# A change to a kernel

A Trainium2 kernel in raw Bass. Each change is traced through the code before it is run; then its result is given, and at the end why.

## The inputs

From the reference program:

~~~python
kernel_name = 'mk_conv_seq_d4_conv_nhwc96_r2_2deded'
~~~

The reference program's inputs, by name, type and shape:

~~~text
x: float32 [8, 64, 64, 48]
L0_conv_w_qkv: float32 [48, 144]
L0_conv_b_qkv: float32 [144]
L0_conv_w_ln: float32 [48, 48]
L0_conv_b_ln: float32 [48]
L0_conv_bn_gamma: float32 [48]
L0_conv_bn_beta: float32 [48]
L0_conv_bn_mean: float32 [48]
L0_conv_bn_var: float32 [48]
L0_conv_w1: float32 [1, 1, 96, 96]
L0_conv_b1: float32 [96]
L0_conv_w2: float32 [3, 3, 96, 96]
L0_conv_b2: float32 [96]
L0_conv_w3: float32 [1, 1, 96, 48]
L0_conv_b3: float32 [48]
L1_conv_dw_kernel: float32 [3, 3, 1, 48]
L1_conv_dw_bias: float32 [48]
L1_conv_pw_kernel: float32 [1, 1, 48, 48]
L1_conv_pw_bias: float32 [48]
L1_conv_gamma: float32 [48]
L1_conv_beta: float32 [48]
L1_conv_moving_mean: float32 [48]
L1_conv_moving_var: float32 [48]
L2_conv_Wr: float32 [48, 4]
L2_conv_br: float32 [4]
L2_conv_Wpw: float32 [4, 48, 192]
L2_conv_bpw: float32 [4, 192]
L2_conv_Wdw: float32 [4, 3, 3, 192]
L2_conv_bdw: float32 [4, 192]
L2_conv_Wpwl: float32 [4, 192, 48]
L2_conv_bpwl: float32 [4, 48]
L2_conv_g1: float32 [192]
L2_conv_b1: float32 [192]
L2_conv_m1: float32 [192]
L2_conv_v1: float32 [192]
L2_conv_g2: float32 [192]
L2_conv_b2: float32 [192]
L2_conv_m2: float32 [192]
L2_conv_v2: float32 [192]
L2_conv_g3: float32 [48]
L2_conv_b3: float32 [48]
L2_conv_m3: float32 [48]
L2_conv_v3: float32 [48]
L3_conv_dw_kernel: float32 [3, 3, 1, 48]
L3_conv_dw_bias: float32 [48]
L3_conv_pw_kernel: float32 [1, 1, 48, 48]
L3_conv_pw_bias: float32 [48]
L3_conv_gamma: float32 [48]
L3_conv_beta: float32 [48]
L3_conv_moving_mean: float32 [48]
L3_conv_moving_var: float32 [48]
~~~

## The kernel

This version passes the check below. Parts that the changes do not touch are left out, as marked.

~~~python
from contextlib import ExitStack
import concourse.bass as bass
from concourse import mybir
F32 = mybir.dt.float32
F32R = mybir.dt.float32r
ALU = mybir.AluOpType
ACT = mybir.ActivationFunctionType
AX = mybir.AxisListType
IMAGES, H, W, C = 8, 64, 64, 48
C2 = 2 * C
TOKENS = H * W
PAIRS = H // 2
HALF = TOKENS // 2
WQ = 4
RUN = W // WQ
EXPERTS = 4
M = 192
M1 = 128
M2 = M - M1
TAPS = 9
WP = W + 2
BANK = 512
CHUNKS = TOKENS // BANK
PCHUNKS = HALF // BANK
ROWS = BANK // W
Q_AT, X_AT, K_AT, TOK = 0, C, 2 * C, 3 * C + 1
SUMS = 2 * C + 1
BN_EPS = 1e-3
SLOPE = 0.2
L0, L1, L3, L2 = 0, 1, 2, 3
Z_VAR, Z_GAMMA, Z_MEAN, Z_BETA, Z_BLN, Z_B3, Z_B2 = range(7)
Z_ROWS = 7
T_VAR, T_GAMMA, T_MEAN, T_BETA = 0, 3, 6, 9
T_DWB1, T_PWB1, T_DWB3, T_PWB3 = 12, 13, 14, 15
T_S1, T_S3, T_BPWL = 16, 28, 40
T_ROWS = 44
U_VAR, U_GAMMA, U_MEAN, U_BETA, U_BPW, U_BDW, U_WDW = 0, 2, 4, 6, 8, 12, 16
U_ROWS = U_WDW + EXPERTS * TAPS
Y_DW, Y_DWB, Y_B1, Y_B3 = 0, 2 * TAPS, 2 * TAPS + 2, 2 * TAPS + 4
Y_ALL = Y_B3 + 1
E_BOTTOM, E_OTHER, E_ALL = M1, M1 + M2, M1 + 3 * M2
BEHIND = 128 - C2
APART = C2 - BEHIND
B_COPIES, WT_COPIES, X2_COPIES = 7, 16, 4
X_LOADS = 3 * WQ
Y1_BUFFERS = 3
class Ring:
    def __init__(self, banks, readers, first_free=False):
        assert len(readers) % 2 == 0
        self.banks, self.readers, self.first_free = banks, readers, first_free
    def bank(self, k):
        return self.banks[k % 2]
    def take(self, pe, image, k):
        sem, each, nth = self.readers[k - 2]
        if k >= 2:
            pe.wait_ge(sem, image * each + nth)
        elif not self.first_free and (not isinstance(image, int) or image > 0):
            pe.wait_ge(sem, image * each)
        return self.banks[k % 2]
class Chain:
    def __init__(self, sem, each):
        self.sem, self.each = sem, each
    def begin(self, engine, image):
        self.engine, self.image, self.k = engine, image, 0
    def __call__(self, instruction):
        instruction.then_inc(self.sem, 1)
        self.k += 1
        self.engine.wait_ge(self.sem, self.image * self.each + self.k)
    def end(self):
        assert self.k == self.each, self.k
def columns(ap, offset, dims):
    return bass.AP(ap.tensor, ap.offset + offset, [list(ap.ap[0])] + [list(d) for d in dims])
def twice(row_ap):
    (rs, rn), (es, en) = row_ap.ap
    return bass.AP(row_ap.tensor, row_ap.offset, [[rs, rn], [0, 2], [es, en]])
def conv_chain_kernel(nc, a, out):
    ctx = ExitStack()
    with ctx:
        def sb(name, shape, dt=F32):
            return ctx.enter_context(nc.sbuf_tensor(name, shape, dt))
        def sem(name):
            return ctx.enter_context(nc.semaphore(name))
        def row(name):
            return a[name].rearrange("(o n) -> o n", o=1)
# ... lines 85 to 121 left out
        y1 = sb("y1", [C2, Y1_BUFFERS, BANK])
        y1_parts = sb("y1_parts", [128, 2, H + 2, WP], F32R)
        y1_h, y1_l = (y1_parts[0:C2, part, :, :] for part in range(2))
# ... lines 125 to 141 left out
        def scratch(partitions, width):
            at = scratch_used[0]
            scratch_used[0] += width
            assert scratch_used[0] <= (H + 2) * WP
            return h1a_flat[0:partitions, at:at + width]
        tab0, tab96, tab192 = scratch(Z_ROWS, C2), scratch(T_ROWS, C2), scratch(U_ROWS, M)
        wqkv, wln, w1a, w1b = scratch(C + 1, 3 * C), scratch(C, C), scratch(C, C2), scratch(C2 + 1, C2)
# ... lines 149 to 153 left out
        wt_beside = {n: [ot[0:C2, (2 * k + part) * 3 * C2:(2 * k + part + 1) * 3 * C2].rearrange("p (k o) -> p k o", k=3)
                         for part in range(2)] for k, n in enumerate((L1, L3))}
        w2_f, wt_f = scratch(C2, TAPS * C2), scratch(C2, 6 * C2)
        banks = [ctx.enter_context(nc.psum_tensor(f"bank{n}", [128, BANK], F32)) for n in range(8)]
        norm_loaded = sem("norm_loaded")
        first_loaded, w2_loaded, loaded = sem("first_loaded"), sem("w2_loaded"), sem("loaded")
        wt_placed = sem("wt_placed")
        cleared, masks_ready = sem("cleared"), sem("masks_ready")
        prep_pe, prep_dve, prep_act = (sem(n) for n in ("prep_pe", "prep_dve", "prep_act"))
        x_loaded = sem("x_loaded")
        xt_done, qk_done, g_done, m2_done, xqt_done = (sem(n) for n in ("xt_done", "qk_done", "g_done", "m2_done", "xqt_done"))
        conv1_done, conv2_done, w3_done, l1_done = (sem(n) for n in ("conv1_done", "conv2_done", "w3_done", "l1_done"))
        rw_done, expand_done, project_done, l3_done, outt_done = (sem(n) for n in ("rw_done", "expand_done", "project_done", "l3_done", "outt_done"))
        xcm_ready, squared, q4_ready, root_q, root_k = (sem(n) for n in ("xcm_ready", "squared", "q4_ready", "root_q", "root_k"))
        norm_q, norm_k = sem("norm_q"), sem("norm_k")
        u_ready, q_scaled, k_scaled = sem("u_ready"), sem("q_scaled"), sem("k_scaled")
        gt_ready, w1_ready = sem("gt_ready"), sem("w1_ready")
        xq_ready, y1_linear, y1_max, y1h_ready, y1l_ready, y1l_last = (
            sem(n) for n in ("xq_ready", "y1_linear", "y1_max", "y1h_ready", "y1l_ready", "y1l_last"))
        y2_slope, y2_ready, v_ready, ah1_ready, al1_ready = (sem(n) for n in ("y2_slope", "y2_ready", "v_ready", "ah1_ready", "al1_ready"))
        b_copied = {n: (sem(f"b{n}_first_copied"), sem(f"b{n}_rest_copied")) for n in (L1, L3)}
        x2_ready, x2h_ready, x2l_ready, x2_copied = (sem(n) for n in ("x2_ready", "x2h_ready", "x2l_ready", "x2_copied"))
        mean_ready, rwz_ready, rw_ready = (sem(n) for n in ("mean_ready", "rwz_ready", "rw_ready"))
        tap1_ready = sem("tap1_ready")
        diag_ready, taps_done = sem("diag_ready"), sem("taps_done")
        h1b_ready, h1a_ready, h2_ready = (sem(n) for n in ("h1b_ready", "h1a_ready", "h2_ready"))
        v3_ready, ah3_ready, al3_ready = (sem(n) for n in ("v3_ready", "ah3_ready", "al3_ready"))
        sync_waits = sem("sync_waits")
        outc_ready, ot_ready, stored = sem("outc_ready"), sem("ot_ready"), sem("stored")
        attn_chain, attn2_chain = Chain(sem("attn_chain"), 5), Chain(sem("attn2_chain"), 2)
        weight_chain = Chain(sem("weight_chain"), 11)
        rk_ready, mean_sum, pc_ready = sem("rk_ready"), sem("mean_sum"), sem("pc_ready")
        project_weight_chain = Chain(sem("project_weight_chain"), 4)
        tap_step = sem("tap_step")
        A_XT, A_QK, A_G, A_M2, A_XQ = 0, 4, 12, 13, 14
        ring_a = Ring(banks[0:2], [(xcm_ready, 4, n + 1) for n in range(4)]
                      + [(squared, 16, 2 * n + 2) for n in range(8)]
                      + [(gt_ready, 2, 2), (w1_ready, 1, 1)]
                      + [(xq_ready, CHUNKS, n + 1) for n in range(CHUNKS)])
        B_W3, B_L1, B_RW, B_HALO, B_E = 0, 4, 8, 9, 10
        ring_b = Ring(banks[2:4], [(v_ready, PCHUNKS, n + 1) for n in range(PCHUNKS)]
                      + [(x2_ready, PCHUNKS, n + 1) for n in range(PCHUNKS)]
                      + [(rwz_ready, 1, 1), (h1b_ready, 6, 2)]
                      + [(h1b_ready, 6, n + 3) for n in range(4)] + [(h1a_ready, 8, n + 1) for n in range(8)])
        C_1, C_2 = 0, 8
        ring_c = Ring(banks[4:6], [(y1_linear, CHUNKS, n + 1) for n in range(CHUNKS)]
                      + [(y2_ready, CHUNKS, n + 1) for n in range(CHUNKS)])
        D_P, D_L3, D_OUT = 0, 4, 8
        ring_d = Ring(banks[6:8], [(ah3_ready, PCHUNKS, n + 1) for n in range(PCHUNKS)]
                      + [(outc_ready, PCHUNKS, n + 1) for n in range(PCHUNKS)]
                      + [(ot_ready, 4, n + 1) for n in range(4)], first_free=True)
        UNIT_ROWS = 2 * ROWS
        OTHER_UNITS = PAIRS // UNIT_ROWS
        UNITS = OTHER_UNITS + H // UNIT_ROWS
        FIRST_STEPS, PAIR_STEPS = 2 * TAPS, 2 * (TAPS - 1)
        TAP_STEPS = FIRST_STEPS + (UNITS - 2) // 2 * PAIR_STEPS
        BY_CONV1, BY_CONV2, BY_PROJECT = 0, CHUNKS, 2 * CHUNKS
        steps_at = (0, 1, 1, 1, 0, 1, 0, 0) + (8, 5, 5, 5, 5, 4, 4, 4) + (1, 1, 1, 3)
        assert sum(steps_at) == TAP_STEPS
        def unit(n):
            if n < OTHER_UNITS:
                r0 = n * UNIT_ROWS
                return h1b, dwb[:, r0:r0 + UNIT_ROWS, :], 1, r0
            r0 = (n - OTHER_UNITS) * UNIT_ROWS
            return h1a, dwa[:, r0:r0 + UNIT_ROWS, :], 0, r0
        def tap_input(n, t):
            src, _, _, r0 = unit(n)
            return src[:, r0 + t // 3:r0 + t // 3 + UNIT_ROWS, t % 3:t % 3 + W]
        def tap_of_step(s):
            if s < FIRST_STEPS:
                return s % 2, s // 2
            pair, rest = divmod(s - FIRST_STEPS, PAIR_STEPS)
            return 2 + 2 * pair + rest % 2, 1 + rest // 2
        def last_step(n):
            return FIRST_STEPS + n // 2 * PAIR_STEPS - 1 + n % 2
        def finished_at(place):
            done = sum(steps_at[:place])
            return [n for n in range(UNITS) if done < last_step(n) <= done + steps_at[place]]
        PE_UNITS = (2, 3)
        PE_CHUNKS = len(PE_UNITS) * UNIT_ROWS * W // BANK
        PE_BANKS = (0, 1, 4, 5)
        tap_diag = tok[:, :, :, :].rearrange("p b i c -> p (b i c)")[:, 0:TAPS * 128]
        loads, first_loads = [], []
        def load(dst, src):
            loads.append((dst, src))
        def both(table, r0, rows, src):
            return table[r0:r0 + rows, :].rearrange("r (a c) -> r a c", a=2), twice(src)
# ... lines 241 to 250 left out
        NORM_LOADS = 9
# ... lines 252 to 261 left out
        for r0, name in ((T_S1, "L1_conv_dw_kernel"), (T_S3, "L3_conv_dw_kernel")):
            dw = a[name].rearrange("h w o c -> h (w o) c")
            for g, (even, odd) in enumerate(((1, 2), (0, 1), (None, 0), (2, None))):
                for par, kh in enumerate((even, odd)):
                    if kh is not None:
                        load(tab96[r0 + 3 * g:r0 + 3 * g + 3, par * C:(par + 1) * C], dw[kh])
# ... lines 268 to 279 left out
        br_row = row("L2_conv_br")
        load(br[:, :], bass.AP(br_row.tensor, br_row.offset, [[0, 128], [1, EXPERTS]]))
        for r0, name in ((U_VAR, "L2_conv_v1"), (U_VAR + 1, "L2_conv_v2"), (U_GAMMA, "L2_conv_g1"),
                         (U_GAMMA + 1, "L2_conv_g2"), (U_MEAN, "L2_conv_m1"), (U_MEAN + 1, "L2_conv_m2"),
                         (U_BETA, "L2_conv_b1"), (U_BETA + 1, "L2_conv_b2")):
            load(tab192[r0:r0 + 1, :], row(name))
        for r0, rows, src in ((U_BPW, EXPERTS, a["L2_conv_bpw"]), (U_BDW, EXPERTS, a["L2_conv_bdw"]),
                              (U_WDW, EXPERTS * TAPS, a["L2_conv_Wdw"].rearrange("e h w m -> (e h w) m"))):
            load(tab192[r0:r0 + rows, :], src)
        cleared_tiles = [w1b, tab96, w3eo]
        def y1_tokens(k):
            return columns(y1[:, :, :], (k % Y1_BUFFERS) * BANK, [[WQ, PAIRS], [1, WQ], [128, 4]])
        def y1_view(tile, k):
            par, i0 = k // 4, 4 * (k % 4)
            return columns(tile[:, :, :], (1 + par) * WP + 1 + i0, [[2 * WP, PAIRS], [RUN, WQ], [1, 4]])
        def tokens(at, outer=()):
            return columns(tok[:, :, :, :], at, [*outer, [TOK, 2 * RUN], [1, C]])
        def token(par, i, at, n):
            return tok[:, par, i, at:at + n]
        def after(engine, semaphore, value):
            if not isinstance(value, int) or value > 0:
                engine.wait_ge(semaphore, value)
        marks = {}
        H1B_WRITES, H1A_WRITES = 6, 8
        POOL_CHUNKS = CHUNKS - 1
        BEFORE = -1
        expand_beside = {BEFORE: (0, 1), 7: (), 8: (9, 10, 11), **{k: (k + 2,) for k in range(7)}}
        block = ctx.enter_context(nc.Block())
        @block.vector
        def _(dve):
            for n, tile in enumerate(cleared_tiles):
                nc.vector.memset(tile[:], 0.0).then_inc(cleared, 1)
            steps = [0]
            def step(instruction, name=None):
                instruction.then_inc(prep_dve, 1)
                steps[0] += 1
                dve.wait_ge(prep_dve, steps[0])
                if name is not None:
                    marks[name] = steps[0]
# ... lines 319 to 328 left out
            def fold_norm(inv, shift, gamma, mean, beta):
                step(nc.vector.reciprocal(inv, inv))
                step(nc.vector.tensor_tensor(inv, inv, gamma, ALU.mult))
                step(nc.vector.tensor_tensor(shift, inv, mean, ALU.mult))
                step(nc.vector.tensor_tensor(shift, beta, shift, ALU.subtract))
# ... lines 334 to 375 left out
            def prepare_norms():
                dve.wait_ge(prep_pe, 10)
                step(nc.vector.tensor_copy(col96[:, :], banks[7][0:C2, 0:T_ROWS]))
                step(nc.vector.tensor_copy(colm[:, :, :], banks[6][:, 0:2 * 64].rearrange("p (c u) -> p c u", c=2)[:, :, 0:U_ROWS]), "columns")
                step(nc.vector.tensor_scalar_add(inv96[:, L1:], col96[:, T_VAR:T_VAR + 3], BN_EPS))
                step(nc.vector.tensor_scalar_add(invm[:, :, :], colm[:, :, U_VAR:U_VAR + 2], BN_EPS), "variances")
# ... lines 382 to 442 left out
            def norms_end(image):
                attn2_chain.begin(dve, image)
                dve.wait_ge(root_q, image + 1)
                attn2_chain(nc.vector.reciprocal(r[:, 0, :], s2[:, 0, :]))
                attn2_chain(nc.vector.tensor_tensor(r[:, 0, :], r[:, 0, :], u[:, 0, :], ALU.mult))
                q = tokens(Q_AT)
                nc.vector.tensor_tensor(q, q, columns(r[:, :, :], 0, [[1, 2 * RUN], [0, C]]), ALU.mult).then_inc(q_scaled, 1)
                attn2_chain.end()
            def sums_out(image):
                bank = ring_a.bank(A_G)
                dve.wait_ge(g_done, image + 1)
                nc.vector.tensor_copy(gt[:, :], bank[0:SUMS, 0:C]).then_inc(gt_ready, 1)
                nc.vector.tensor_tensor(gm[:, :], bank[0:SUMS, 0:C], gram_mask[:, :], ALU.mult).then_inc(gt_ready, 1)
            def conv1_weights(image):
                bank = ring_a.bank(A_M2)
                dve.wait_ge(m2_done, image + 1)
                nc.vector.tensor_scalar_max(rk[:, :], bank[0:C, C2:C2 + 1], 1e-12).then_inc(norm_k, 1)
                dve.wait_ge(root_k, image + 1)
                nc.vector.reciprocal(rk[:, :], rk[:, :]).then_inc(rk_ready, 1)
                dve.wait_ge(rk_ready, image + 1)
                nc.vector.tensor_scalar(w1_cur[0:C, :], bank[0:C, 0:C2], rk[:, 0:1], None, ALU.mult).then_inc(w1_ready, 1)
            def depthwise_at(image, place, steps=slice(None)):
                if image is not None:
                    done = sum(steps_at[:place])
                    chosen = range(done, done + steps_at[place])[steps]
                    depthwise(image, chosen.start, chosen.stop)
            def depthwise(image, s0, s1, skipped=0):
                for s in range(s0, s1):
# ... lines 471 to 476 left out
                    if n >= 2 and t == 1:
                        dve.wait_ge(tap1_ready, (UNITS - 2) * image + n - 1 - (len(PE_UNITS) if skipped else 0))
                    if t == 0:
                        nc.vector.tensor_scalar(dst, tap_input(n, 0), weight, dyn[:, Y_DWB + c:Y_DWB + c + 1],
                                                ALU.mult, ALU.add).then_inc(tap_step, 1)
                    else:
                        dve.wait_ge(tap_step, TAP_STEPS * image + s - 1 - skipped)
                        nc.vector.scalar_tensor_tensor(out=dst, in0=tap_input(n, t), scalar=weight,
                                                       in1=dst, op0=ALU.mult, op1=ALU.add).then_inc(tap_step, 1)
            def halo_out(f):
                bank = ring_b.bank(B_HALO)
                dve.wait_ge(expand_done, 13 * f + 1)
                for n, (half, r) in enumerate(((slice(0, M2), PAIRS + 1), (slice(M2, M1), 0))):
                    nc.vector.tensor_scalar(h1b[half, r, 1:W + 1], bank[half, n * W:(n + 1) * W],
                                            dyn[half, Y_B1 + 1:Y_B1 + 2], 0.0, ALU.add, ALU.max).then_inc(h1b_ready, 1)
            def h1b_rows(f, n):
                par, g = n % 2, n // 2
                r0 = 1 + 2 * ROWS * g + par
                dve.wait_ge(expand_done, 13 * f + n + 2)
                nc.vector.tensor_scalar(h1b[:, r0:r0 + 2 * ROWS - 1:2, 1:W + 1],
                                        ring_b.bank(B_E + n)[:, :].rearrange("p (j w) -> p j w", w=W),
                                        dyn[:, Y_B1 + 1:Y_B1 + 2], 0.0, ALU.add, ALU.max).then_inc(h1b_ready, 1)
            def conv1_out(image, f):
                if image is not None:
                    after(dve, l3_done, PCHUNKS * (image - 1))
                    after(dve, x2_copied, 16 * X2_COPIES * image)
                if f is not None:
                    halo_out(f)
                for k in range(BEFORE, CHUNKS + 1):
                    for n in expand_beside[k] if f is not None else ():
                        if n < 4:
                            h1b_rows(f, n)
                    if k < 1 or image is None:
                        continue
                    depthwise_at(f, BY_CONV1 + k - 1)
                    dve.wait_ge(y1_linear, CHUNKS * image + k)
                    buffer = (k - 1) % Y1_BUFFERS
                    nc.vector.scalar_tensor_tensor(out=y1[:, buffer, :], in0=y1[:, buffer, :], scalar=SLOPE,
                                                   in1=y1[:, buffer, :], op0=ALU.mult, op1=ALU.max).then_inc(y1_max, 1)
                if image is not None:
                    dve.wait_ge(y1h_ready, CHUNKS * image + CHUNKS)
                    nc.vector.tensor_tensor(y1_view(y1_l, CHUNKS - 1), y1_tokens(CHUNKS - 1),
                                            y1_view(y1_h, CHUNKS - 1).bitcast(F32), ALU.subtract).then_inc(y1l_last, 1)
            def conv2_out(f, back):
                for k in range(CHUNKS):
                    low = k // 2 - 1 if k >= 3 and k % 2 == 1 else None
                    if low is None:
                        depthwise_at(back, BY_CONV2 + k)
                    else:
                        depthwise_at(back, BY_CONV2 + k, steps=slice(0, 1))
                        l1_low_part(f, low)
                        depthwise_at(back, BY_CONV2 + k, steps=slice(1, None))
                    dve.wait_ge(y2_slope, CHUNKS * f + k + 1)
                    dst = y2[(k // 2) % 2][:, (k % 2) * BANK:(k % 2 + 1) * BANK]
                    nc.vector.scalar_tensor_tensor(out=dst, in0=ring_c.bank(C_2 + k)[0:C2, :],
                                                   scalar=col0[:, Z_B2:Z_B2 + 1], in1=dst,
                                                   op0=ALU.add, op1=ALU.max).then_inc(y2_ready, 1)
                    if k >= 2 and k % 2 == 0:
                        w3_out(f, k // 2 - 1)
            def w3_out(f, m):
                dve.wait_ge(w3_done, PCHUNKS * f + m + 1)
                if m >= 2:
                    dve.wait_ge(ah1_ready, PCHUNKS * f + m - 1)
                x_in = columns(xcm[0:C2, :], m * ROWS * WQ, [[1, ROWS * WQ], [128, RUN]])
                nc.vector.scalar_tensor_tensor(
                    out=v[:, m % 2, :].rearrange("p (a b) -> p a b", b=RUN),
                    in0=ring_b.bank(B_W3 + m)[0:C2, :].rearrange("p (a b) -> p a b", b=RUN),
                    scalar=col0[:, Z_B3:Z_B3 + 1], in1=x_in, op0=ALU.add, op1=ALU.add).then_inc(v_ready, 1)
            def l1_low_part(f, m):
                dve.wait_ge(ah1_ready, PCHUNKS * f + m + 1)
                low_part(a_h[L1], a_l[L1], v, m).then_inc(al1_ready, 1)
            def low_part(hi, lo, src, m):
                rows = slice(m * ROWS + 1, (m + 1) * ROWS + 1)
                return nc.vector.scalar_tensor_tensor(
                    out=lo[:, rows, 1:W + 1], in0=src[:, m % 2, :].rearrange("p (j w) -> p j w", w=W), scalar=0.0,
                    in1=hi[:, rows, 1:W + 1].bitcast(F32), op0=ALU.max, op1=ALU.subtract)
            def l3_low_part(b, m):
                dve.wait_ge(v3_ready, PCHUNKS * b + m + 1)
                dve.wait_ge(ah3_ready, PCHUNKS * b + m + 1)
                low_part(a_h[L3], a_l[L3], v, m).then_inc(al3_ready, 1)
            def x2_low_part(f, m):
                dve.wait_ge(x2h_ready, PCHUNKS * f + m + 1)
                rows = slice(m * ROWS, (m + 1) * ROWS)
                nc.vector.tensor_tensor(x2_l[:, rows, :], y1[:, m % 2, :].rearrange("p (j w) -> p j w", w=W),
                                        x2_h[:, rows, :].bitcast(F32), ALU.subtract).then_inc(x2l_ready, 1)
            def mean_out(f):
                dve.wait_ge(x2_ready, PCHUNKS * f + PCHUNKS)
                nc.vector.tensor_reduce(mean[:, :], msum[:, :], axis=AX.X, op=ALU.add).then_inc(mean_sum, 1)
                dve.wait_ge(mean_sum, f + 1)
                nc.vector.tensor_scalar(mean_b[:, :], ones[0:C2, :], mean[:, 0:1], 1.0 / TOKENS, ALU.mult, ALU.mult)\
                    .then_inc(mean_ready, 1)
            def route(f):
                dve.wait_ge(rw_done, f + 1)
                nc.vector.tensor_tensor(rwz[:, :], ring_b.bank(B_RW)[:, 0:EXPERTS], br[:, :], ALU.add).then_inc(rwz_ready, 1)
            def mix(chain, dst, src):
                chain(nc.vector.tensor_scalar(dst, src[:, 0, :], rw[0:dst.shape[0], 0:1], None, ALU.mult))
                for e in range(1, EXPERTS):
                    chain(nc.vector.scalar_tensor_tensor(out=dst, in0=src[:, e, :], scalar=rw[0:dst.shape[0], e:e + 1],
                                                         in1=dst, op0=ALU.mult, op1=ALU.add))
# ... lines 576 to 644 left out
        def wait(sp, semaphore, value):
            if not isinstance(value, int) or value > 0:
                sp.wait_ge(semaphore, value)
                sp.sem_inc(sync_waits, 1)
        def x_rows(image):
            return a["x"][image].rearrange("(j b) (q i) c -> b q j i c", b=2, q=WQ)
        def load_x(sp, image):
            src = x_rows(image)
            wait(sp, xqt_done, CHUNKS * image)
            for n in range(2 * WQ):
                par, q = n % 2, n // 2
                sp.dma_start(tok[q::WQ, par, :, X_AT:X_AT + C], src[par, q]).then_inc(x_loaded, 16)
            for q in range(WQ):
                sp.dma_start(tok[q::WQ, 1, :, Q_AT:Q_AT + C], src[0, q]).then_inc(x_loaded, 16)
        def copy_beside(sp, n, half):
            r0, rows = half * PAIRS // 2, PAIRS // 2
# ... lines 661 to 673 left out
        def copy_x2(sp, f):
            wait(sp, x2h_ready, PCHUNKS * f + PCHUNKS)
            wait(sp, x2l_ready, PCHUNKS * f + PCHUNKS)
            wait(sp, project_done, PCHUNKS * f)
            for par in range(2):
                for n, src in enumerate((x2_h, x2_l)):
                    sp.dma_start(x2[par][n * C:(n + 1) * C, :].bitcast(F32).rearrange("p (j w) -> p j w", w=W),
                                 src[par * C:(par + 1) * C, :, :].bitcast(F32)).then_inc(x2_copied, 16)
        def store(sp, image):
            wait(sp, ot_ready, 4 * image + 4)
            dst = out[image].rearrange("(j b) (q i) c -> q j b (i c)", b=2, q=WQ)
            for q in range(WQ):
                sp.dma_start(dst[q], ot[q::WQ, :].rearrange("p (b n) -> p b n", b=2)).then_inc(stored, 16)
        def beside_l1(sp, f):
            for half in range(2):
                chunks = 3 + half
                wait(sp, ah1_ready, PCHUNKS * f + chunks)
                wait(sp, al1_ready, PCHUNKS * f + chunks)
                wait(sp, conv2_done, CHUNKS * f + 3 + 2 * half)
                copy_beside(sp, L1, half)
        def beside_l3(sp, b, l1_images):
            for half in range(2):
                wait(sp, l1_done, PCHUNKS * l1_images - 2 + 2 * half)
                chunks = 3 + half
                wait(sp, ah3_ready, PCHUNKS * b + chunks)
                wait(sp, al3_ready, PCHUNKS * b + chunks)
                copy_beside(sp, L3, half)
        @block.sync
        def _(sp):
# ... lines 703 to 719 left out
            def iteration(f, attn, back):
                if attn is not None:
                    load_x(sp, attn)
                beside_l1(sp, f)
                if back is not None:
                    beside_l3(sp, back, f + 1)
                copy_x2(sp, f)
                if back is not None:
                    store(sp, back)
# ... lines 729 to 733 left out
            store(sp, IMAGES - 1)
            sp.wait_ge(stored, 16 * WQ * IMAGES)
        @block.gpsimd
        def _(pool):
            nc.gpsimd.memset(ident[:, :], 0.0).then_inc(masks_ready, 1)
            nc.gpsimd.memset(gram_mask[:, :], 0.0).then_inc(masks_ready, 1)
            pool.wait_ge(masks_ready, 2)
            nc.gpsimd.affine_select(out=ident[:, :], in_=ident[:, :], compare_op=ALU.not_equal, fill=1.0,
                                    base=0, pattern=[[-1, 128]], channel_multiplier=1).then_inc(masks_ready, 1)
            nc.gpsimd.affine_select(out=gram_mask[:, :], in_=gram_mask[:, :], compare_op=ALU.not_equal, fill=1.0,
                                    base=-C, pattern=[[-1, C]], channel_multiplier=1).then_inc(masks_ready, 1)
            def scale_k(image):
                pool.wait_ge(squared, 16 * image + 16)
                pool.wait_ge(u_ready, image + 1)
                k = tokens(K_AT)
                nc.gpsimd.tensor_tensor(k, k, columns(u[:, :, :], 2 * RUN, [[1, 2 * RUN], [0, C]]), ALU.mult).then_inc(k_scaled, 1)
            def split_y1(image):
                for k in range(POOL_CHUNKS):
                    pool.wait_ge(y1h_ready, CHUNKS * image + k + 1)
                    nc.gpsimd.tensor_tensor(y1_view(y1_l, k), y1_tokens(k), y1_view(y1_h, k).bitcast(F32),
                                            ALU.subtract).then_inc(y1l_ready, 1)
            scale_k(0)
            split_y1(0)
            with pool.Fori(1, IMAGES) as image:
                scale_k(image)
                split_y1(image)
        @block.tensor
        def _(pe):
            pe.wait_ge(norm_loaded, 16 * NORM_LOADS)
            pe.wait_ge(masks_ready, 4)
            nc.tensor.transpose(banks[0][0:C2, 0:Z_ROWS], tab0[:, :], ident[0:Z_ROWS, 0:Z_ROWS]).then_inc(prep_pe, 1)
            pe.wait_ge(prep_dve, marks["bn_fold"])
# ... lines 766 to 775 left out
            def prepare_columns():
                pe.wait_ge(loaded, 16 * len(loads))
                nc.tensor.transpose(banks[7][0:C2, 0:T_ROWS], tab96[:, :], ident[0:T_ROWS, 0:T_ROWS]).then_inc(prep_pe, 1)
                nc.tensor.transpose(banks[6][:, 0:U_ROWS], tab192[:, 0:M1], ident[0:U_ROWS, 0:U_ROWS]).then_inc(prep_pe, 1)
                for half in range(2):
                    nc.tensor.matmul(banks[6][half * M2:(half + 1) * M2, 64:64 + U_ROWS], tab192[:, M1:M],
                                     ident[0:U_ROWS, 0:U_ROWS], start=True, stop=True).then_inc(prep_pe, 1)
            def prepare_biases():
                pe.wait_ge(prep_dve, marks["columns"])
                for n, (layer, t) in enumerate(((L1, T_DWB1), (L3, T_DWB3))):
                    nc.tensor.matmul(banks[7][0:C2, 64 + n:65 + n], pw[layer][0:C, :], col96[0:C, t:t + 1],
                                     start=True, stop=True).then_inc(prep_pe, 1)
            def transpose_x(image, chunks):
                for n in chunks:
                    if n == 0:
                        pe.wait_ge(x_loaded, 16 * X_LOADS * (image + 1))
                    bank = ring_a.take(pe, image, A_XT + n)
                    for m in range(4):
                        i = 4 * n + m
                        last = nc.tensor.transpose(bank[0:C2, m * 128:(m + 1) * 128],
                                                   token(1, i, Q_AT, C2), ident[:, :])
                    last.then_inc(xt_done, 1)
            def attention_scores(image):
                for n in range(8):
                    bank = ring_a.take(pe, image, A_QK + n)
                    if n % 2 == 0:
                        pe.wait_ge(xcm_ready, 4 * image + n // 2 + 1)
                    for m in range(2):
                        i = 2 * n + m
                        last = nc.tensor.matmul(bank[:, m * 2 * C2:(m + 1) * 2 * C2], xcm[:, i * 128:(i + 1) * 128],
                                                qkw[:, :], start=True, stop=True)
                    last.then_inc(qk_done, 1)
            def attention_sums(image):
                bank = ring_a.take(pe, image, A_G)
                pe.wait_ge(k_scaled, image + 1)
                for par in range(2):
                    for i in range(RUN):
                        first, final = par == 0 and i == 0, par == 1 and i == RUN - 1
                        last = nc.tensor.matmul(bank[0:SUMS, 0:C], token(par, i, X_AT, SUMS), token(par, i, K_AT, C),
                                                start=first, stop=final)
                last.then_inc(g_done, 1)
            def attention_weights(image):
                bank = ring_a.take(pe, image, A_M2)
                pe.wait_ge(gt_ready, 2 * image + 2)
                nc.tensor.matmul(bank[0:C, 0:C2], gt[:, :], wva_aug[:, :], start=True, stop=True)
                nc.tensor.matmul(bank[0:C, C2:C2 + 1], gm[:, :], ones[0:SUMS, 0:1], start=True, stop=True).then_inc(m2_done, 1)
            def conv1(image, f):
                for k in range(BEFORE, CHUNKS + 1):
# ... lines 824 to 832 left out
                    if image is not None and k > 0:
                        if k == 1:
                            pe.wait_ge(w1_ready, image + 1)
                        bank = ring_c.take(pe, image, C_1 + k - 1)
                        pe.wait_ge(xq_ready, CHUNKS * image + k)
                        nc.tensor.matmul(bank[0:C2, :], w1_cur[:, :], xq[:, (k - 1) % 2, :], start=True, stop=True)\
                            .then_inc(conv1_done, 1)
                    for n in expand_beside[k] if f is not None else ():
                        expand(f, n)
            def conv2(image):
                for k in range(CHUNKS):
                    bank = ring_c.take(pe, image, C_2 + k)
                    for n, (wgt, src) in enumerate(((w2_h, y1_h), (w2_l, y1_h), (w2_h, y1_l))):
                        if k == 0 and n == 0:
                            pe.wait_ge(y1h_ready, CHUNKS * image + CHUNKS)
                        if k == 0 and n == 2:
                            pe.wait_ge(y1l_ready, POOL_CHUNKS * image + POOL_CHUNKS)
                            pe.wait_ge(y1l_last, image + 1)
                        for t in range(TAPS):
                            rows, cols = slice(k * ROWS + t // 3, k * ROWS + t // 3 + ROWS), slice(t % 3, t % 3 + W)
# ... lines 853 to 857 left out
            def w3(image, m):
                bank = ring_b.take(pe, image, B_W3 + m)
                pe.wait_ge(y2_ready, CHUNKS * image + 2 * m + 2)
                rows = y2[m % 2].rearrange("p (j b w) -> p j b w", b=2, w=W)
                for par in range(2):
                    last = nc.tensor.matmul(bank[0:C2, :], w3eo[:, par, :], rows[:, :, par, :], start=par == 0, stop=par == 1)
                last.then_inc(w3_done, 1)
# ... lines 865 to 878 left out
            def routing(image):
                bank = ring_b.take(pe, image, B_RW)
                pe.wait_ge(mean_ready, image + 1)
                nc.tensor.matmul(bank[:, 0:EXPERTS], mean_b[:, :], wr[:, :], start=True, stop=True).then_inc(rw_done, 1)
            def expand_rows(out_ap, at, par, rows, start, stop):
                src = x2[par][:, rows.start * W:rows.stop * W]
                nc.tensor.matmul(out_ap, ew_h[:, at:at + M1], src, start=start, stop=False)
                return nc.tensor.matmul(out_ap, ew_l[:, at:at + M1], src, start=False, stop=stop)
            def expand_halo(image):
                pe.wait_ge(weight_chain.sem, weight_chain.each * (image + 1))
                pe.wait_ge(x2_copied, 16 * X2_COPIES * (image + 1))
                bank = ring_b.take(pe, image, B_HALO)
                half = PAIRS // 2
                expand_rows(bank[:, 0:W], E_OTHER, 0, slice(half, half + 1), True, True)
                expand_rows(bank[:, W:2 * W], E_BOTTOM, 1, slice(half - 1, half), True, True).then_inc(expand_done, 1)
            def expand(image, n):
                bank = ring_b.take(pe, image, B_E + n)
                par, g = n % 2, (n if n < 4 else n - 4) // 2
                parts = (((E_OTHER, g), (E_BOTTOM, g + 2)) if n < 4 else ((0, g),))
                for part, (at, g) in enumerate(parts):
                    last = expand_rows(bank[:, :], at, par, slice(g * ROWS, (g + 1) * ROWS), part == 0, part == len(parts) - 1)
                last.then_inc(expand_done, 1)
            def last_taps(image):
                pe.wait_ge(diag_ready, TAPS)
                for n, b in enumerate(PE_BANKS):
                    pe.wait_ge(h1a_ready, H1A_WRITES * image + 2 * (((n + 1) * ROWS + 1) // (2 * ROWS) + 1))
                    for t in range(TAPS):
                        r0 = n * ROWS + t // 3
                        last = nc.tensor.matmul(banks[b][:, :], tap_diag[:, t * 128:(t + 1) * 128],
                                                h1a[:, r0:r0 + ROWS, t % 3:t % 3 + W], start=t == 0, stop=t == TAPS - 1)
                    last.then_inc(taps_done, 1)
# ... lines 910 to 930 left out
            def out_tokens(image):
                for n in range(4):
                    bank = ring_d.take(pe, image, D_OUT + n)
                    if n == 0:
                        pe.wait_ge(outc_ready, PCHUNKS * image + PCHUNKS)
                    for m in range(4):
                        i = 4 * n + m
                        last = nc.tensor.transpose(bank[:, m * C2:(m + 1) * C2], outc[:, i::RUN], ident[0:C2, 0:C2])
                    last.then_inc(outt_done, 1)
            def l1(image, chunks):
                pair_conv(image, L1, ring_b, B_L1, l1_done, chunks)
            def l3(image):
                pair_conv(image, L3, ring_d, D_L3, l3_done, range(PCHUNKS))
# ... lines 944 to 996 left out
        def _(act):
# ... lines 998 to 1000 left out
            def x_out(image, chunks):
                for n in chunks:
                    act.wait_ge(xt_done, 4 * image + n + 1)
                    nc.scalar.activation(xcm[0:C2, n * BANK:(n + 1) * BANK], ring_a.bank(A_XT + n)[0:C2, :], ACT.Copy)\
                        .then_inc(xcm_ready, 1)
            def scores_out(image):
                for n in range(8):
                    act.wait_ge(qk_done, 8 * image + n + 1)
                    src = ring_a.bank(A_QK + n)[:, 0:4 * C2].rearrange("p (m b s c) -> p m b s c", m=2, b=2, s=2)
                    for s, at in enumerate((Q_AT, K_AT)):
                        dst = columns(tok[:, :, :, :], 2 * n * TOK + at, [[TOK, 2], [RUN * TOK, 2], [1, C]])
                        nc.scalar.activation(dst, src[:, :, :, s, :], ACT.Square).then_inc(squared, 1)
            def fourth_powers(image):
                act.wait_ge(squared, 16 * image + 16)
                nc.scalar.activation(q4.rearrange("p (n c) -> p n c", c=C), tokens(Q_AT), ACT.Square).then_inc(q4_ready, 1)
            def root_of_q(image):
                act.wait_ge(norm_q, image + 1)
                nc.scalar.activation(s2[:, 0, :], s2[:, 0, :], ACT.Sqrt).then_inc(root_q, 1)
            def root_of_k(image):
                act.wait_ge(norm_k, image + 1)
                nc.scalar.activation(rk[:, :], rk[:, :], ACT.Sqrt, scale=float(TOKENS)).then_inc(root_k, 1)
            def conv1_high(image, f):
                for k in range(BEFORE, CHUNKS + 1):
                    if image is not None and 0 <= k < CHUNKS:
                        act.wait_ge(xqt_done, CHUNKS * image + k + 1)
                        if k >= 2:
                            act.wait_ge(conv1_done, CHUNKS * image + k - 1)
                        nc.scalar.activation(xq[0:C2, k % 2, :], ring_a.bank(A_XQ + k)[0:C2, :], ACT.Copy).then_inc(xq_ready, 1)
                    if image is not None and k > 0:
                        act.wait_ge(conv1_done, CHUNKS * image + k)
                        if k > Y1_BUFFERS:
                            act.wait_ge(y1l_ready, POOL_CHUNKS * image + k - Y1_BUFFERS)
                        else:
                            after(act, y1l_last, image)
                        nc.scalar.activation(y1[:, (k - 1) % Y1_BUFFERS, :], ring_c.bank(C_1 + k - 1)[0:C2, :], ACT.Copy)\
                            .then_inc(y1_linear, 1)
                    if image is not None and k > 1:
                        y1_high_part(image, k - 2)
                    for i, n in enumerate(expand_beside[k] if f is not None else ()):
                        if n >= 4:
                            h1a_rows(f, n)
                        if k == CHUNKS and i == 0 and image is not None:
                            y1_high_part(image, CHUNKS - 1)
                if f is None:
                    y1_high_part(image, CHUNKS - 1)
            def y1_high_part(image, k):
                act.wait_ge(y1_max, CHUNKS * image + k + 1)
                nc.scalar.activation(y1_view(y1_h, k), y1_tokens(k), ACT.Copy).then_inc(y1h_ready, 1)
            def first_tap(image, n):
                _, dst, c, _ = unit(n)
                if n == PE_UNITS[0]:
                    act.wait_ge(h1a_ready, H1A_WRITES * (image + 1))
                nc.scalar.activation(dst, tap_input(n, 0), ACT.Identity, bias=dyn[:, Y_DWB + c:Y_DWB + c + 1],
                                     scale=dyn[:, Y_DW + c * TAPS:Y_DW + c * TAPS + 1]).then_inc(tap1_ready, 1)
            def finish_unit(image, n, skipped=0):
                _, dst, _, _ = unit(n)
                act.wait_ge(tap_step, TAP_STEPS * image + last_step(n) - skipped)
                nc.scalar.activation(dst, dst, ACT.Relu).then_inc(h2_ready, 1)
            def conv2_slope(f, back):
                if back is not None:
                    first_tap(back, 2)
                    first_tap(back, 3)
                for k in range(CHUNKS):
                    act.wait_ge(conv2_done, CHUNKS * f + k + 1)
                    after(act, w3_done, PCHUNKS * f + k // 2 - 1)
                    nc.scalar.activation(y2[(k // 2) % 2][:, (k % 2) * BANK:(k % 2 + 1) * BANK],
                                         ring_c.bank(C_2 + k)[0:C2, :], ACT.Identity, bias=b2s[:, 0:1], scale=SLOPE)\
                        .then_inc(y2_slope, 1)
                    if back is not None:
                        for n in {2: (4,), 3: (5,)}.get(k, ()):
                            first_tap(back, n)
                        for n in finished_at(BY_CONV2 + k):
                            finish_unit(back, n)
                    if k >= 2 and k % 2 == 0:
                        l1_high_part(f, k // 2 - 1)
            def l1_high_part(f, m):
                act.wait_ge(v_ready, PCHUNKS * f + m + 1)
                high_part(a_h[L1], v, m).then_inc(ah1_ready, 1)
            def high_part(hi, src, m):
                return nc.scalar.activation(hi[:, m * ROWS + 1:(m + 1) * ROWS + 1, 1:W + 1],
                                            src[:, m % 2, :].rearrange("p (j w) -> p j w", w=W), ACT.Relu)
            def project_affine(b, l1_images, m):
                act.wait_ge(project_done, PCHUNKS * b + m + 1)
                if m < 2:
                    act.wait_ge(al1_ready, PCHUNKS * l1_images + m - 1)
                else:
                    act.wait_ge(al3_ready, PCHUNKS * b + m - 1)
                src, bias = ring_d.bank(D_P + m)[0:C2, :], dyn[0:C2, Y_B3:Y_B3 + 1]
                nc.scalar.activation(v[:, m % 2, :], src, ACT.Relu, bias=bias).then_inc(v3_ready, 1)
                nc.scalar.activation(a_h[L3][:, m * ROWS + 1:(m + 1) * ROWS + 1, 1:W + 1],
                                     src.rearrange("p (j w) -> p j w", w=W), ACT.Relu, bias=bias).then_inc(ah3_ready, 1)
            def l1_out(f, chunks):
                for m in chunks:
                    act.wait_ge(l1_done, PCHUNKS * f + m + 1)
                    if m >= 2:
                        act.wait_ge(x2l_ready, PCHUNKS * f + m - 1)
                    x2_m = y1[:, m % 2, :]
                    nc.scalar.activation(x2_m, ring_b.bank(B_L1 + m)[0:C2, :], ACT.Identity,
                                         bias=conv_bias[:, 0:1], scale=inv96[:, L1:L1 + 1],
                                         accum_out=msum[:, m:m + 1]).then_inc(x2_ready, 1)
                    act.wait_ge(x2_ready, PCHUNKS * f + m + 1)
                    nc.scalar.activation(x2_h[:, m * ROWS:(m + 1) * ROWS, :], x2_m.rearrange("p (j w) -> p j w", w=W), ACT.Copy)\
                        .then_inc(x2h_ready, 1)
            def route(f):
                act.wait_ge(rwz_ready, f + 1)
                nc.scalar.activation(rw[:, :], rwz[:, :], ACT.Sigmoid).then_inc(rw_ready, 1)
            def l3_out(b, chunks):
                for m in chunks:
                    act.wait_ge(l3_done, PCHUNKS * b + m + 1)
                    nc.scalar.activation(outc[:, m * BANK:(m + 1) * BANK], ring_d.bank(D_L3 + m)[0:C2, :], ACT.Identity,
                                         bias=conv_bias[:, 1:2], scale=inv96[:, L3:L3 + 1]).then_inc(outc_ready, 1)
            def tokens_out(b):
                for n in range(4):
                    act.wait_ge(outt_done, 4 * b + n + 1)
                    src = ring_d.bank(D_OUT + n)[:, 0:4 * C2].rearrange("p (i b c) -> p b i c", b=2, c=C)
                    dst = columns(ot, 4 * n * C, [[RUN * C, 2], [C, 4], [1, C]])
                    nc.scalar.activation(dst, src, ACT.Copy).then_inc(ot_ready, 1)
            def h1a_rows(f, n):
                par, g = n % 2, (n - 4) // 2
                r0 = 1 + 2 * ROWS * g + par
                act.wait_ge(expand_done, 13 * f + n + 2)
                nc.scalar.activation(h1a[:, r0:r0 + 2 * ROWS - 1:2, 1:W + 1],
                                     ring_b.bank(B_E + n)[:, :].rearrange("p (j w) -> p j w", w=W), ACT.Relu,
                                     bias=dyn[:, Y_B1:Y_B1 + 1]).then_inc(h1a_ready, 1)
            def iteration(f, attn, back):
# ... lines 1126 to 1151 left out
                    l3_out(back, (0, 1))
                if attn is not None:
                    root_of_q(attn)
                if back is not None:
                    l3_out(back, (2, 3))
                    tokens_out(back)
                if attn is not None:
                    root_of_k(attn)
                act.wait_ge(weight_chain.sem, weight_chain.each * (f + 1))
                for t in range(TAPS) if attn is None else ():
                    nc.scalar.activation(tap_diag[:, t * 128:(t + 1) * 128], ident[:, :], ACT.Copy,
                                         scale=dyn[:, Y_DW + t:Y_DW + t + 1]).then_inc(diag_ready, 1)
                conv1_high(attn, f)
            x_out(0, range(4))
            scores_out(0)
            fourth_powers(0)
            root_of_q(0)
            root_of_k(0)
            conv1_high(0, None)
            act.wait_ge(prep_dve, marks["variances"])
            nc.scalar.activation(inv96[:, L1:], inv96[:, L1:], ACT.Sqrt).then_inc(prep_act, 1)
            nc.scalar.activation(invm[:, :, :], invm[:, :, :], ACT.Sqrt).then_inc(prep_act, 1)
            act.wait_ge(prep_dve, marks["pairs"])
            iteration(0, 1, None)
            with act.Fori(1, IMAGES - 1) as f:
                iteration(f, f + 1, f - 1)
            iteration(IMAGES - 1, None, IMAGES - 2)
            act.wait_ge(h1a_ready, H1A_WRITES * IMAGES)
            for n in range(OTHER_UNITS + len(PE_UNITS), UNITS):
                first_tap(IMAGES - 1, n)
            for n in range(OTHER_UNITS):
                finish_unit(IMAGES - 1, n)
            for n, b in enumerate(PE_BANKS):
                act.wait_ge(taps_done, n + 1)
                nc.scalar.activation(dwa[:, n * ROWS:(n + 1) * ROWS, :], banks[b][:, :].rearrange("p (j w) -> p j w", w=W),
# ... lines 1187 to 1193 left out
def kernel(**inputs):
# ... lines 1195 to 1200 left out
    for name, value in inputs.items():
        value = _np.ascontiguousarray(value)
        arrays[f"in_{name}_dram"] = value
        args[name] = nc.dram_tensor(f"in_{name}_dram", value.shape, _mybir.dt.from_np(value.dtype), kind="ExternalInput").ap()
    out = nc.dram_tensor("out_dram", (IMAGES, H, W, C), _mybir.dt.float32, kind="ExternalOutput").ap()
# ... lines 1206 to 1208 left out
~~~

## The check

Each version is built for the chip and then run in the instruction-level simulator with its race detector on. The run must end, and the outputs must be finite and agree with the reference within bounds. A version can fail by a data race, a semaphore race, a deadlock, NaN or inf, wrong values, a read of memory that it has not written, or a refusal by the build. The simulator fills memory that was never written with NaN and refuses most reads of bytes that still belong to an earlier tile.

## Change 1, to the kernel above

~~~diff
--- before.py
+++ after.py
@@ -168,8 +168,8 @@
         norm_q, norm_k = sem("norm_q"), sem("norm_k")
         u_ready, q_scaled, k_scaled = sem("u_ready"), sem("q_scaled"), sem("k_scaled")
         gt_ready, w1_ready = sem("gt_ready"), sem("w1_ready")
-        xq_ready, y1_linear, y1_max, y1h_ready, y1l_ready, y1l_last = (
-            sem(n) for n in ("xq_ready", "y1_linear", "y1_max", "y1h_ready", "y1l_ready", "y1l_last"))
+        xq_ready, y1_slope, y1_max, y1h_ready, y1l_ready, y1l_last = (
+            sem(n) for n in ("xq_ready", "y1_slope", "y1_max", "y1h_ready", "y1l_ready", "y1l_last"))
         y2_slope, y2_ready, v_ready, ah1_ready, al1_ready = (sem(n) for n in ("y2_slope", "y2_ready", "v_ready", "ah1_ready", "al1_ready"))
         b_copied = {n: (sem(f"b{n}_first_copied"), sem(f"b{n}_rest_copied")) for n in (L1, L3)}
         x2_ready, x2h_ready, x2l_ready, x2_copied = (sem(n) for n in ("x2_ready", "x2h_ready", "x2l_ready", "x2_copied"))
@@ -196,7 +196,7 @@
                       + [(rwz_ready, 1, 1), (h1b_ready, 6, 2)]
                       + [(h1b_ready, 6, n + 3) for n in range(4)] + [(h1a_ready, 8, n + 1) for n in range(8)])
         C_1, C_2 = 0, 8
-        ring_c = Ring(banks[4:6], [(y1_linear, CHUNKS, n + 1) for n in range(CHUNKS)]
+        ring_c = Ring(banks[4:6], [(y1_max, CHUNKS, n + 1) for n in range(CHUNKS)]
                       + [(y2_ready, CHUNKS, n + 1) for n in range(CHUNKS)])
         D_P, D_L3, D_OUT = 0, 4, 8
         ring_d = Ring(banks[6:8], [(ah3_ready, PCHUNKS, n + 1) for n in range(PCHUNKS)]
@@ -289,6 +289,8 @@
         cleared_tiles = [w1b, tab96, w3eo]
         def y1_tokens(k):
             return columns(y1[:, :, :], (k % Y1_BUFFERS) * BANK, [[WQ, PAIRS], [1, WQ], [128, 4]])
+        def bank_tokens(bank):
+            return columns(bank, 0, [[WQ, PAIRS], [1, WQ], [128, 4]])
         def y1_view(tile, k):
             par, i0 = k // 4, 4 * (k % 4)
             return columns(tile[:, :, :], (1 + par) * WP + 1 + i0, [[2 * WP, PAIRS], [RUN, WQ], [1, 4]])
@@ -509,11 +511,12 @@
                     if k < 1 or image is None:
                         continue
                     depthwise_at(f, BY_CONV1 + k - 1)
-                    dve.wait_ge(y1_linear, CHUNKS * image + k)
-                    buffer = (k - 1) % Y1_BUFFERS
-                    nc.vector.scalar_tensor_tensor(out=y1[:, buffer, :], in0=y1[:, buffer, :], scalar=SLOPE,
-                                                   in1=y1[:, buffer, :], op0=ALU.mult, op1=ALU.max).then_inc(y1_max, 1)
+                    dve.wait_ge(y1_slope, CHUNKS * image + k)
+                    bank, buffer = ring_c.bank(C_1 + k - 1)[0:C2, :], (k - 1) % Y1_BUFFERS
+                    nc.vector.tensor_tensor(y1_view(y1_h, k - 1), bank_tokens(bank), y1_tokens(k - 1), ALU.max).then_inc(y1h_ready, 1)
+                    nc.vector.tensor_tensor(y1[:, buffer, :], bank, y1[:, buffer, :], ALU.max).then_inc(y1_max, 1)
                 if image is not None:
+                    dve.wait_ge(y1_max, CHUNKS * image + CHUNKS)
                     dve.wait_ge(y1h_ready, CHUNKS * image + CHUNKS)
                     nc.vector.tensor_tensor(y1_view(y1_l, CHUNKS - 1), y1_tokens(CHUNKS - 1),
                                             y1_view(y1_h, CHUNKS - 1).bitcast(F32), ALU.subtract).then_inc(y1l_last, 1)
@@ -750,6 +753,7 @@
             def split_y1(image):
                 for k in range(POOL_CHUNKS):
                     pool.wait_ge(y1h_ready, CHUNKS * image + k + 1)
+                    pool.wait_ge(y1_max, CHUNKS * image + k + 1)
                     nc.gpsimd.tensor_tensor(y1_view(y1_l, k), y1_tokens(k), y1_view(y1_h, k).bitcast(F32),
                                             ALU.subtract).then_inc(y1l_ready, 1)
             scale_k(0)
@@ -1019,7 +1023,7 @@
             def root_of_k(image):
                 act.wait_ge(norm_k, image + 1)
                 nc.scalar.activation(rk[:, :], rk[:, :], ACT.Sqrt, scale=float(TOKENS)).then_inc(root_k, 1)
-            def conv1_high(image, f):
+            def conv1_slope(image, f):
                 for k in range(BEFORE, CHUNKS + 1):
                     if image is not None and 0 <= k < CHUNKS:
                         act.wait_ge(xqt_done, CHUNKS * image + k + 1)
@@ -1032,20 +1036,11 @@
                             act.wait_ge(y1l_ready, POOL_CHUNKS * image + k - Y1_BUFFERS)
                         else:
                             after(act, y1l_last, image)
-                        nc.scalar.activation(y1[:, (k - 1) % Y1_BUFFERS, :], ring_c.bank(C_1 + k - 1)[0:C2, :], ACT.Copy)\
-                            .then_inc(y1_linear, 1)
-                    if image is not None and k > 1:
-                        y1_high_part(image, k - 2)
-                    for i, n in enumerate(expand_beside[k] if f is not None else ()):
+                        nc.scalar.activation(y1[:, (k - 1) % Y1_BUFFERS, :], ring_c.bank(C_1 + k - 1)[0:C2, :], ACT.Copy, scale=SLOPE)\
+                            .then_inc(y1_slope, 1)
+                    for n in expand_beside[k] if f is not None else ():
                         if n >= 4:
                             h1a_rows(f, n)
-                        if k == CHUNKS and i == 0 and image is not None:
-                            y1_high_part(image, CHUNKS - 1)
-                if f is None:
-                    y1_high_part(image, CHUNKS - 1)
-            def y1_high_part(image, k):
-                act.wait_ge(y1_max, CHUNKS * image + k + 1)
-                nc.scalar.activation(y1_view(y1_h, k), y1_tokens(k), ACT.Copy).then_inc(y1h_ready, 1)
             def first_tap(image, n):
                 _, dst, c, _ = unit(n)
                 if n == PE_UNITS[0]:
@@ -1161,13 +1156,13 @@
                 for t in range(TAPS) if attn is None else ():
                     nc.scalar.activation(tap_diag[:, t * 128:(t + 1) * 128], ident[:, :], ACT.Copy,
                                          scale=dyn[:, Y_DW + t:Y_DW + t + 1]).then_inc(diag_ready, 1)
-                conv1_high(attn, f)
+                conv1_slope(attn, f)
             x_out(0, range(4))
             scores_out(0)
             fourth_powers(0)
             root_of_q(0)
             root_of_k(0)
-            conv1_high(0, None)
+            conv1_slope(0, None)
             act.wait_ge(prep_dve, marks["variances"])
             nc.scalar.activation(inv96[:, L1:], inv96[:, L1:], ACT.Sqrt).then_inc(prep_act, 1)
             nc.scalar.activation(invm[:, :, :], invm[:, :, :], ACT.Sqrt).then_inc(prep_act, 1)
~~~

### Trace

1. The hunks in order.
- The semaphore `y1_linear` becomes `y1_slope`.
- `ring_c` (banks 4 and 5) has `y1_max` as the reader count for its first eight entries.
- `bank_tokens` is a new view of a PSUM bank.
- In `conv1_out`, DVE now does two `tensor_tensor` max operations. One writes `y1_h` and increments `y1h_ready`; the other writes `y1` in place and increments `y1_max`. A `y1_max` wait is added before the last subtract.
- `split_y1` on Pool gains a wait on `y1_max`.
- `conv1_high` becomes `conv1_slope`: ACT writes `y1` with `scale=SLOPE`. `y1_high_part` and its `y1_max` waits are gone.
- The two callers are renamed.

2. Values. ACT stores 0.2·x in `y1[:, (k-1)%3, :]`. DVE then computes max(x, 0.2·x) from the bank and that buffer, which is the same leaky function as `in0*SLOPE` max `in1`. Neither DVE operation reads the other's result: the first reads bank and buffer and writes `y1_h`, the second reads bank and buffer and writes the buffer. The low part is still `y1` minus `y1_h`, with `y1` holding the max.

3. The new view. `bank_tokens` gives [[4,32],[1,4],[128,4]]; the largest index is 31·4+3+3·128 = 511, inside a 512-word bank. `y1_tokens(k-1)` has the same dims at offset ((k-1)%3)·512, and `y1_view(y1_h, k-1)` has counts 32, 4, 4. All three walk j, q, i in the same order. `bank` is sliced to `[0:C2, :]`, so `columns` takes 96 partitions. Chunk 5: par 1, i0 = 4, buffer 2, bank 5.

4. Operand legality. Each DVE operation has one PSUM input and one SBUF input; the Trainium skill's PSUM page allows at most one tensor input from PSUM. The read is fp32 and both outputs are in SBUF. The F32R output from a DVE `tensor_tensor` is the same type that the `y1l_last` subtract writes. The ACT copy takes an immediate scale and starts at partition 0.

5. Does the second DVE operation overwrite `y1` while the first still reads it? No wait stands between them. This is a write after a read on one engine. The skill's PSUM page says the queue is strict FIFO, and its Vector page says the next operation does not start until the pipe empties; the Vector page's warning concerns a read after a write, where a late write is missed. Here the first operation consumes its input before the second starts, and the bytes it writes (`y1_h`) are not read by the second. The page's hang needs two SBUF tensor inputs in different quadrants; here there is one. The order holds.

6. Reads after these writes. Pool chunk k waits `y1h_ready` and `y1_max` at 8·image+k+1. For chunk 0 of image 0 both must be 1, so `y1` and `y1_h` are final. Chunk 7 on DVE waits both at 8·image+8, covering the same-engine read after write. PE's `conv2` waits `y1h_ready` at 8·image+8, the count that eight DVE increments now give. Each semaphore has one printed producer, and its increments are in order.

7. Bank reuse. Can PE overwrite a bank before DVE's reads end? For chunk 2 of image 0, `take` uses `readers[0]` = (`y1_max`, 8, 1), so it waits `y1_max >= 1`. That comes from the later of the two DVE reads, and FIFO order puts the first before it. ACT read the bank before `y1_slope`, for which DVE waited. `C_2 + 0` waits `y1_max >= 8·image+7` and `C_2 + 1` waits +8. ACT and DVE touch the same bank only in sequence: slope 2 is on bank 5 while DVE works on bank 4, and slope 3 needs PE chunk 2, after `y1_max` 1. No bank collision.

8. Buffer reuse of `y1`. ACT trip k = 4 writes buffer 0 and waits `y1l_ready >= 7·image+1`, so Pool has read chunk 0, itself after DVE's two operations on it. At k = 8 it waits +5: chunk 4, buffer 1, and chunk 7 takes buffer 1. For k = 1 to 3, `y1l_last >= image` covers the old chunk 7. Old chunks 5 and 6 were read by Pool before `conv2` passed its `y1l_ready` wait, and ACT has waited on `conv2_done` since. `x2_m` also uses buffers 0 and 1, but ACT's write there stands at the same place as before, behind the `weight_chain` wait.

9. A moved writer: is DVE ordered behind earlier users of `y1_h`? The old image's `conv2` reads finish before `conv2_done`, then `y2_slope`, for which DVE waits in `conv2_out`; `y1_slope` also follows `conv1_done` of the new image, issued behind all of them on PE, whose matmuls complete in order. The `l3_done` and `x2_copied` waits stand at the head of `conv1_out`, so any sharing with x2 or L3 tiles is covered for DVE directly. Pool's old reads are covered as in step 8. For image 0, DVE stands behind its own stream and behind ACT through `y1_slope`.

10. The removed ACT waits on `y1_max`. Did `h1a_rows` lean on them? n = 4 runs at k = 2 and waits `expand_done >= 13f+6`. `expand` follows the `weight_chain` wait in `expand_halo`, which follows DVE's prior work in program order, so scratch in `h1a` at f = 0 is covered for DVE's reads. Old taps reading `h1a` are covered by ACT's `finish_unit` waits on `tap_step`. With `attn` None the old code had no `y1_max` wait there either, and those same lines carry the order.

11. Deadlock? Slope k needs `conv1_done` k, which needs `y1_max` k-2, which needs slope k-2: the chain descends. Slope 4 needs Pool chunk 0, then `y1_max` 1. DVE at k = 1 first runs `h1b_rows(f, 3)`, needing `expand` 3, which PE issues at its k = 1 after chunk 0, a chunk with no `y1_max` wait. ACT no longer waits on `y1_max` before `h1a_rows`, which removes an edge. The steps of `depthwise` in conv1 number 4, all below `FIRST_STEPS` 18, so no `tap1_ready` wait arises. No cycle.

12. Parts of `conv1`, `iteration`, `prepare_conv2` and `depthwise` are left out; whether prep work touches banks 4 and 5 after conv1 of image 0 cannot be read from the printed lines.

13. Weighing. No fault was found. The riskiest new access is DVE's in-place write of `y1` directly behind the strided read of the same buffer; the FIFO order with pipe drain closes it. Next is DVE's extra read of banks 4 and 5, closed by `ring_c` now counting `y1_max`. The forecast is that the version passes.

Verdict before the run: it passes the check (chance of passing: 88 in 100).

### Result

The version failed with a data race.

~~~text
RaceCondition: Single-core race (core 0)
WRITE(y1) without proper synchronization with prior op READ(y1) which is DVE instruction #67, but this WRITE is only synchronized with DVE instructions through #66.
Prior Instruction I-188 : DVE TensorTensor wait:S[y1_slope]>=1 out=[dt.float32r@y1_parts_set+67:[[8712, 96], [132, 32], [16, 4], [1, 4]]] in=[dt.float32@bank4_set:[[512, 96], [1, 128], [128, 4]], dt.float32@y1_set:[[1536, 96], [1, 128], [128, 4]]] op=AluOpType.max  update:S[y1h_ready]++1
Current Instruction I-189 : DVE TensorTensor out=[dt.float32@y1_set:[[1536, 96], [1, 512]]] in=[dt.float32@bank4_set:[[512, 96], [1, 512]], dt.float32@y1_set:[[1536, 96], [1, 512]]] op=AluOpType.max  update:S[y1_max]++1
~~~

## Trying a fix

The message names I-188, the first new max in `conv1_out`, as the prior read: it reads `y1` at offset 0 in [[1, 128], [128, 4]], all 512 words of buffer 0. I-189, the second max, writes the same 512 words in place. No wait stands between them, so DVE is synchronized only through #66 while the read is #67. Step 5 examined this pair and wrongly let queue order close it. The change split one in-place operation into two. A repair must hold the write until the first max completes. `y1h_ready` counts exactly that: eight increments for each earlier image plus k here. Waiting between the two keeps both operations. The last subtract already waits on both counts, and the printed Pool reads wait too; no other place has this slip.

~~~diff
--- before.py
+++ after.py
@@ -515,4 +515,5 @@
                     bank, buffer = ring_c.bank(C_1 + k - 1)[0:C2, :], (k - 1) % Y1_BUFFERS
                     nc.vector.tensor_tensor(y1_view(y1_h, k - 1), bank_tokens(bank), y1_tokens(k - 1), ALU.max).then_inc(y1h_ready, 1)
+                    dve.wait_ge(y1h_ready, CHUNKS * image + k)
                     nc.vector.tensor_tensor(y1[:, buffer, :], bank, y1[:, buffer, :], ALU.max).then_inc(y1_max, 1)
                 if image is not None:
~~~

For image 0 and k = 1 the wait asks for 1, which I-188 itself supplies, so it cannot deadlock. Each later trip asks for exactly the count its own first max gives. That max's bank read still comes before `y1_max`, the count that releases `ring_c`. A remaining risk is a hidden fault in a later image, where the writer of `y1_h` moved from ACT to DVE and some sharing rests on left-out lines. Passing is likely. Chance of passing: 86 in 100.

The patched version passed the check.

The run confirms that a wait on `y1h_ready` between the two maxes removes the race; the patched version was not run on a chip. The patch cures the fault: the in-place write now waits for the earlier read to complete. It keeps the whole change. The forecast's worry about sharing in left-out lines was a guess, and no later fault showed.

## Why change 1 failed

The rule comes from the message: the checker does not accept issue order on DVE for a write after a read. Before the change, one in-place DVE operation per trip did the work, and ACT's reader `y1_high_part` waited on `y1_max`.

Chip effect, not run: unclear. The staleness that step 5 cites was measured for a read after a write, and this pair is a write after a read.

The trace in hindsight. Step 5 asked the right question and closed it wrongly: "the next operation does not start until the pipe empties". The same Vector page calls the drain a gap between starts and adds that an instruction that is not held starts earlier. By its model the second operation is not held: inputs and outputs of both start in quadrant 0 of each memory.

The page's warning about reads after writes was taken as permission for the opposite direction. The kernel's `step`, `Chain` and `tap_step` show it placing waits between dependent DVE operations.

Step 7 also used FIFO order when it let `y1_max` cover the first operation's bank read: "FIFO order puts the first before it". That use was sound: `y1_max` comes from the later of the two operations, so PE's wait covers both bank reads with or without the patch; only DVE's own in-place write of `y1` lacked an order. Step 13 named the faulty access as the riskiest and repeated the wrong closure.

To carry over. When one DVE operation is split into two and the second writes in place what the first reads, look for an explicit drain between them or a wait that only the first's completion can satisfy, directly or through other waits; this race detector does not take FIFO issue or the automatic pipe drain as that order.
